# Graph layer: neighbour averaging, linear attention and routed expert feed-forward

A Trainium2 kernel in Tile, and a series of changes to it. Each change is traced through the code, then its result is given.

The kernel normalises 625 tokens, counts 20000 edges into an adjacency matrix with one-hot matmuls, and runs two neighbour-mean layers beside a linear attention. Their sum `x2` is normalised into `xfn`, scattered by expert slot into the DRAM buffer `xsd`, passed through ranked experts into `ysd`, gathered back and added to a shared expert. Most weights come from one queue, `st`, whose pieces are split into a high part by the scalar engine and a low part by a subtraction, so that three matmuls give most of the products. Large activations share six slots of the tag `big`, matmul results share eight PSUM banks, and dependencies tracked per tile order the engines and the DMAs. Adjacency counts that the packed form cannot hold, and tokens beyond an expert's capacity, go through conditional blocks.

## The inputs

The reference program's inputs, by name, type and shape:

~~~text
x: float32 [625, 1024]
src: int32 [20000]
dst: int32 [20000]
L0_gnn_W_self0: float32 [1024, 1024]
L0_gnn_W_neigh0: float32 [1024, 1024]
L0_gnn_b0: float32 [1024]
L0_gnn_W_self1: float32 [1024, 1024]
L0_gnn_W_neigh1: float32 [1024, 1024]
L0_gnn_b1: float32 [1024]
L0_mix_Wq: float32 [1024, 1024]
L0_mix_Wk: float32 [1024, 1024]
L0_mix_Wv: float32 [1024, 1024]
L0_mix_Wo: float32 [1024, 1024]
L0_mix_bo: float32 [1024]
L0_ffn_router_w: float32 [1024, 8]
L0_ffn_w1: float32 [8, 1024, 1024]
L0_ffn_w2: float32 [8, 1024, 1024]
L0_ffn_shared_gate_up: float32 [1024, 2048]
L0_ffn_shared_down: float32 [1024, 1024]
L0_ffn_shared_gate_w: float32 [1024, 1]
~~~

## The kernel

This version passes the check below. Parts that the changes do not touch are left out, as marked.

~~~python
from contextlib import ExitStack
import concourse.bass as bass
import concourse.tile as tile
from concourse import mybir
from concourse.bass import ds
from concourse._compat import with_exitstack
from concourse.masks import make_identity
F32 = mybir.dt.float32
F32R = mybir.dt.float32r
F16 = mybir.dt.float16
BF16 = mybir.dt.bfloat16
I32 = mybir.dt.int32
U32 = mybir.dt.uint32
AF = mybir.ActivationFunctionType
ALU = mybir.AluOpType
AX = mybir.AxisListType
N = 625
T = 128
NT = -(-N // T)
NP = N + 1
D = 1024
KT = D // 128
XP = NT * T
E = 20000
NG = 10
ET = 125
CH = E // (ET * NG)
EP = E // (2 * ET)
WIN = 128
SPAN = NP + WIN
BITS = 5
HW = 313
RING = 40
NE = 8
CAPS = (224, 224, 224, 160, 160, 160, 128, 128)
WIDE = 6
REG = sum(CAPS)
OVB = 8
ROWS = REG + OVB * 128
TURNED = [(half, 2 * g + u) for g in range(2) for half in range(2) for u in range(2)]
RANKS = (0, 1, 2, 6, 3, 4, 5, 7)
WARM = 20
MORE = 3
PARTS = ((0, 314), (314, 312))
EPS = 1e-5
MAGIC = 1.5 * 2.0 ** 23
def rows(t):
    return slice(0, min(T, N - t * T))
def cols(t):
    return slice(t * T, min((t + 1) * T, N))
def pieces(t):
    n = min(T, N - t * T)
    m = n // 16 * 16
    return [(slice(t * T + a, t * T + b), slice(a, b)) for a, b in ((0, m), (m, n)) if b > a]
@with_exitstack
def gps_layer(ctx: ExitStack, tc: tile.TileContext, x, src, dst,
              ws0, wn0, b0, ws1, wn1, b1, wq, wk, wv, wo, bo,
              router_w, w1, w2, sgu, sdown, sgw, out):
    nc = tc.nc
    const = ctx.enter_context(tc.tile_pool(name="const", bufs=1))
    big = ctx.enter_context(tc.tile_pool(name="big", bufs=6))
    wts = ctx.enter_context(tc.tile_pool(name="wts", bufs=3))
    tmp = ctx.enter_context(tc.tile_pool(name="tmp", bufs=5))
    small = ctx.enter_context(tc.tile_pool(name="small", bufs=4))
    psum = ctx.enter_context(tc.tile_pool(name="psum", bufs=8, space=bass.MemoryType.PSUM))
    dram = ctx.enter_context(tc.tile_pool(name="dram", bufs=1, space=bass.MemoryType.DRAM))
    def slot_t(name, dt=F32R):
        t = big.tile([128, KT, XP], dt, name=name, tag="big")
        return t
    def slot_n(name, dt=F32):
        t = big.tile([128, NT, D], dt, name=name, tag="big")
        return t
    def bank(name="ps"):
        return psum.tile([128, 512], F32, name=name, tag="ps")
    def split(srcap, hi, lo, eng=None, order=lambda ins: ins):
        return (order(nc.scalar.copy(hi, srcap)), order((eng or nc.vector).tensor_sub(lo, srcap, hi.bitcast(F32))))
    class Stream:
        def __init__(self, ahead, pair=None):
            self.pair, self.one, self.ready = pair, None, []
            self.todo, self.loaded, self.ahead, self.raw = [], 0, ahead, {}
            self.used = 0
            self.stop, self.more = None, None
        def add(self, ap):
            self.todo.append(ap)
        def load(self, upto):
            while self.loaded < min(upto, len(self.todo), self.stop or upto):
# ... lines 87 to 91 left out
                elif self.more is not None and self.loaded % 2:
                    r = self.more.tile([128, D], F32, name="wmore", tag="wmore", bufs=MORE)
                else:
                    r = wts.tile([128, D], F32, name="wraw", tag="wraw")
# ... lines 96 to 101 left out
        def next(self, eng=None, **order):
            if self.ready:
                return self.ready.pop(0)
            i = self.used
            self.used += 1
            self.load(max(i + self.ahead, i + 1))
            ap = self.todo[i]
            r = self.raw.pop(i)
            if self.pair is not None:
                hi, lo = self.pair[:, i % 2, 0, :], self.pair[:, i % 2, 1, :]
            else:
                hi = wts.tile([128, D], F32R, name="whi", tag="whi")
                lo = wts.tile([128, D], F32R, name="wlo", tag="wlo")
            split(r, hi, lo, eng, **order)
            b = ap.shape[2]
            return (hi.rearrange("p (a b) -> p a b", b=b), lo.rearrange("p (a b) -> p a b", b=b))
    st = Stream(3)
    def cols_ap(w, o):
        return w.rearrange("(k p) n -> p k n", p=128)[:, :, o * 128:(o + 1) * 128]
    def rows_ap(w, half, u):
        return w.rearrange("(k p) n -> p k n", p=128)[:, 2 * u:2 * u + 2, half * 512:(half + 1) * 512]
    def row_aps(w):
        return [rows_ap(w, half, u) for half in range(2) for u in range(4)]
    def pair_aps(w):
        v = w.rearrange("(k p) n -> p k n", p=128)
        return [v[:, 4 * g:4 * g + 4, q * 256:(q + 1) * 256] for q in range(4) for g in range(2)]
    def add_ws(w, base=0):
        for o in range(KT):
            st.add(cols_ap(w, base + o))
    def add_ts(w):
        for ap in row_aps(w):
            st.add(ap)
    add_ws(wk)
    add_ws(ws0)
    add_ts(wq)
    add_ts(wv)
    add_ts(wo)
    add_ts(wn0)
    add_ts(wn1)
    add_ts(ws1)
    for o in range(KT):
        st.add(cols_ap(sgu, o))
        st.add(cols_ap(sgu, KT + o))
    def turned_aps(w):
        return [rows_ap(w, half, u) for half, u in TURNED]
    turns, turn_v = None, {}
    def ranked(w, aps, r, i):
        if r not in turn_v:
            turn_v[r] = nc.sync.value_load(turns[0:1, r:r + 1], min_val=0, max_val=NE - 1)
        return aps(w[ds(turn_v[r], 1)].rearrange("e k n -> (e k) n"))[i]
    for r in RANKS:
        for w, aps in ((w1, pair_aps), (w2, row_aps)) if r < WIDE else ((w1, row_aps), (w2, turned_aps)):
            for i in range(8):
                st.add(lambda w=w, aps=aps, r=r, i=i: ranked(w, aps, r, i))
    st.stop = len(st.todo)
    add_ts(sdown)
    def ts_half(xh, xl, accs, first=True, last=True, step=None):
        for u in range(4):
            wh, wl = st.next()
            for t in range(NT):
                c, acc = cols(t), accs[t][rows(t), :]
                for k in range(2):
                    kt = 2 * u + k
                    f = first and kt == 0
                    s = last and kt == KT - 1
                    nc.tensor.matmul(acc, xh[:, kt, c], wh[:, k, :], start=f, stop=False)
                    nc.tensor.matmul(acc, xh[:, kt, c], wl[:, k, :], start=False, stop=False)
                    nc.tensor.matmul(acc, xl[:, kt, c], wh[:, k, :], start=False, stop=s)
            if step:
                step(u)
    def ws_tile(xh, xl, accs, parts, last=True, w=None, step=None):
        wh, wl = w or st.next()
        for kt in range(KT):
# ... lines 175 to 183 left out
    atp = at_ctx.enter_context(tc.tile_pool(name="atp", bufs=1))
    edge_ctx = ExitStack()
    edgep = edge_ctx.enter_context(tc.tile_pool(name="edgep", bufs=1))
    warm = const.tile([1, 1], F32, name="warm")
    nc.vector.memset(warm, 1.0)
    nc.scalar.activation(warm, warm, AF.Sqrt)
    ident = const.tile([128, 128], F32, name="ident")
    make_identity(nc, ident)
    iota = edgep.tile([128, HW], F16, name="iota")
    nc.gpsimd.iota(iota, pattern=[[1, HW]], base=0, channel_multiplier=0,
                   allow_small_or_imprecise_dtypes=True)
    cold = edgep.tile([128, 512], BF16, name="cold")
# ... lines 196 to 199 left out
    mid = edgep.tile([128, 1], F32, name="mid")
    nc.gpsimd.memset(mid, MAGIC)
    def stats(xt, mv, half=None, order=None):
        st6 = half if half is not None else small.tile([128, 2, 6], F32, name="bnst")
        for h in range(2):
            if half is None:
                order(nc.vector.bn_stats(st6[:mv.shape[0], h, :], xt[:, h * 512:(h + 1) * 512]))
        (order or (lambda ins: ins))(nc.vector.bn_aggr(mv, st6[:mv.shape[0]]))
    def inv_std(var, y, z, a, order=lambda ins: ins):
        order(nc.vector.tensor_scalar(a, var, EPS, None, op0=ALU.add))
        order(nc.scalar.activation(y, a, AF.Sqrt))
        order(nc.vector.reciprocal(y, y))
        order(nc.vector.tensor_mul(z, y, y))
        order(nc.vector.tensor_mul(z, z, a))
        order(nc.vector.tensor_scalar(z, z, -0.5, 1.5, op0=ALU.mult, op1=ALU.add))
        order(nc.vector.tensor_mul(y, y, z))
    def normalise(eng, yt, xt, mean, y, z):
        if eng is nc.vector:
            nc.vector.tensor_scalar(yt, xt, mean, y, op0=ALU.subtract, op1=ALU.mult)
        else:
            nc.vector.scalar_tensor_tensor(z, mean, -1.0, y, op0=ALU.mult, op1=ALU.mult)
            nc.scalar.activation(yt, xt, AF.Identity, bias=z, scale=y)
    def by_k(nat):
        return nat.rearrange("p (c k) -> p k c", k=KT)
# ... lines 224 to 234 left out
    def pad(*tiles):
        for t in tiles:
            nc.vector.memset(t[:, :, N:NP].bitcast(F32), 0.0)
    def recip(dsttile, a, scratch):
        nc.vector.reciprocal(dsttile, a)
        nc.vector.scalar_tensor_tensor(scratch, dsttile, -1.0, a, op0=ALU.mult, op1=ALU.mult)
        nc.vector.tensor_scalar(scratch, scratch, 2.0, None, op0=ALU.add)
        nc.vector.tensor_mul(dsttile, dsttile, scratch)
    xnh, xnl = slot_t("xnh"), slot_t("xnl")
    pad(xnh, xnl)
    ei = edgep.tile([EP, 2, 2 * ET], I32, name="ei")
    xts = big.tile([128, NT, D], F32, name="xts", tag="big")
    keep = tc.keep_in_program_order
    def load_x(t):
        for r, p in pieces(t):
            keep(nc.sync.dma_start(xts[p, t, :], x[r, :]))
# ... lines 251 to 257 left out
    lnv = const.tile([128, NT, 2], F32, name="lnv")
    nc.vector.memset(lnv, 1.0)
    lnt = const.tile([128, 3, NT], F32, name="lnt")
    def first_stats(t):
        stats(xts[rows(t), t, :], lnv[rows(t), t, :], order=keep)
    def first_scale(t):
        inv_std(lnv[:T, t:t + 1, 1], *(lnt[:T, i, t:t + 1] for i in range(3)), order=keep)
        keep(nc.vector.scalar_tensor_tensor(lnt[:T, 1, t:t + 1], lnv[:T, t:t + 1, 0], -1.0, lnt[:T, 0, t:t + 1],
                                            op0=ALU.mult, op1=ALU.mult))
    def first_norm(t):
        p = rows(t)
        keep(nc.scalar.activation(xts[p, t, :], xts[p, t, :], AF.Identity,
                                  bias=lnt[p, 1, t:t + 1], scale=lnt[p, 0, t:t + 1]))
    def first_turn(t):
        return to_t(xts[rows(t), t, :].rearrange("p (k c) -> p k c", c=128), t, xnh, xnl, keep, dict(order=keep))
    edges = edgep.tile([EP, 2, 2 * ET], F32, name="edges")
    edt = edgep.tile([128, 2, 2, NG, CH // 2], F32, name="edt")
    esrc, edst = edt[:ET, 0], edt[:ET, 1]
    first_dst = edgep.tile([128, NG], F32, name="first_dst")
    first_col = edgep.tile([1, NG], I32, name="first_col")
    def turn_edges():
        pse = bank("psed")[:, :4 * EP].rearrange("p (a b) -> p a b", b=EP)
        for i in range(4):
            nc.tensor.transpose(pse[:ET, i, :], edges[:, i // 2, (i % 2) * ET:(i % 2 + 1) * ET], ident[:EP, :EP])
        keep(nc.scalar.copy(edt[:ET].rearrange("p a h g j -> p (a h) (g j)"), pse[:ET]))
        psf = bank("psf")
        nc.tensor.transpose(psf[:, :EP], edges[:, 1, 0:1].to_broadcast([EP, 128]), ident[:EP, :EP])
        keep(nc.scalar.copy(first_dst, psf[:, :EP].rearrange("p (g j) -> p g j", g=NG)[:, :, 0]))
    shared = big.tile([128, 8 * NP], F32, name="shared", tag="big")
    kbuf = shared[:, 5 * NP:].rearrange("p (i s) -> p i s", s=NP)
    ksum = const.tile([128, KT], F32, name="ksum")
    krs = const.tile([128, KT], F32, name="krs")
    kscr = const.tile([128, KT], F32, name="kscr")
    def keys_back(o):
        ke = kbuf[:, o % 3, :N]
        for t0, n in ((0, NT - 1), (NT - 1, 1)):
            ps = bank("pskt").rearrange("p (a b) -> p a b", b=128)
            p = rows(t0)
            for t in range(n):
                nc.tensor.transpose(ps[p, t, :], ke[:, cols(t0 + t)], ident)
            nc.scalar.copy(knat[p, t0:t0 + n, o * 128:(o + 1) * 128], ps[p, :n, :])
    def keys_exp(o):
        ke = kbuf[:, o % 3, :N]
        mx = small.tile([128, 2], F32, name="mx")
        nc.vector.reduce_max(mx[:, 0:1], ke, axis=AX.X)
        nc.vector.tensor_scalar(mx[:, 1:2], mx[:, 0:1], -1.0, None, op0=ALU.mult)
        nc.scalar.activation(ke, ke, AF.Exp, bias=mx[:, 1:2], accum_out=ksum[:, o:o + 1])
    wks, kps = {}, [None]
    def keys_step(s):
        o, i, h = s // 4, s // 2 % 2, s % 2
        if s < 12:
            o, i = s // 2 % 3, s // 6
        if (o, i, h) == (1, 1, 0):
            wks[3] = st.next()
        if i == 0 and h == 0 and 2 < o < 2 * KT - 1:
            wks[o + 1] = st.next()
        if h == 0:
            kps[0] = bank("psk")
        wh, wl = wks[o]
        c0, n = ((0, 2 * T), (2 * T, NP - 2 * T))[i] if o < 3 else PARTS[i]
        c, ps = slice(c0, c0 + n), kps[0]
        for kt in range(4 * h, 4 * h + 4):
# ... lines 320 to 322 left out
        if h == 1:
            n = min(n, N - c0)
            if o < KT:
                nc.scalar.copy(kbuf[:, o % 3, c0:c0 + n], ps[:, :n])
            else:
                nc.scalar.activation(hself[:, o - KT, c0:c0 + n], ps[:, :n], AF.Identity,
                                     bias=b0t[:, o - KT:o - KT + 1])
    ks = [0]
    def keys_steps(n):
        for _ in range(n):
            k = ks[0]
            ks[0] += 1
            if 8 <= k < 4 * KT + 8 and k % 4 == 0:
                keys_exp((k - 8) // 4)
            if 12 <= k < 4 * KT + 12 and k % 4 == 0:
                keys_back((k - 12) // 4)
            if k < 8 * KT:
                keys_step(k)
    def keys_weights(o):
        wks[o] = st.next(nc.gpsimd, order=keep)
# ... lines 343 to 371 left out
    field = edgep.tile([128, 2, NG, CH // 2], F32, name="field")
    srow = edgep.tile([128, 2, NG, CH // 2], F32, name="srow")
    unit = edgep.tile([128, 2, NG, CH // 2], I32, name="unit")
# ... lines 375 to 383 left out
    hot = big.tile([128, RING, 2 * WIN], F16, name="hot", tag="big")
    packed = edgep.tile([128, SPAN], F32, name="packed")
    nc.gpsimd.memset(packed, 0.0)
    def one_hot(h, i, g):
        e = (slice(0, ET), i // 8, g, slice(i % 8, i % 8 + 1))
        nc.vector.tensor_scalar(h[:ET, :WIN], iota[:ET, :WIN], edst[e], None, op0=ALU.is_equal)
        return nc.vector.tensor_scalar(h[:ET, WIN:], iota[:ET, :WIN], srow[e], unit[e].bitcast(F32),
                                       op0=ALU.is_equal, op1=ALU.mult)
    pa, made, counted, hots = [None], [0], [0], []
    def one_hots(n):
        for _ in range(n):
            c = made[0]
            if c < NG * CH:
                made[0] += 1
                hots.append(one_hot(hot[:, c % RING, :], c % CH, c // CH))
    def count_chunks(n):
        for _ in range(n):
            c = counted[0]
            if c == NG * CH:
                return
            counted[0] += 1
            g, i = c // CH, c % CH
            if i == 0:
                pa[0] = bank("pa")
            h = hot[:ET, c % RING, :]
            nc.tensor.matmul(pa[0][:, :WIN], h[:, WIN:], h[:, :WIN], start=i == 0, stop=i == CH - 1)
            if i == CH - 1:
                with tc.issue_after(hots[-1].ins):
                    first_v = nc.vector.value_load(first_col[0:1, g:g + 1], min_val=0, max_val=N - 1)
                to = packed[:T, ds(first_v, WIN)]
                nc.vector.tensor_add(to, to, pa[0][:T, :WIN])
    with tc.high_priority():
        keys_steps(6)
    b0n = const.tile([KT, 128], F32, name="b0n")
    nc.gpsimd.dma_start(b0n, b0.rearrange("(k p) -> k p", p=128))
    b0t = const.tile([128, KT], F32, name="b0t")
# ... lines 420 to 422 left out
    with tc.issue_after(last[0].ins), tc.issue_after(last[1].ins):
        one_hots(RING)
    knat = slot_n("knat")
    hself = slot_t("hself", F32)
    while ks[0] < 8 * KT:
        keys_steps(1)
        count_chunks(4)
        one_hots(3 if ks[0] < 5 * KT else 4)
    ath = atp.tile([128, NT, XP], F32R, name="ath")
    degs = const.tile([128, 5, NT], F32, name="degs")
    nc.gpsimd.memset(degs, 0.0)
    two = const.tile([128, 2], F32R, name="two")
    nc.vector.memset(two.bitcast(F32), 1.0)
    def unpack():
        for s in range(NT - 1, 0, -1):
            step = 2.0 ** (BITS * (s - 2))
            part = tmp.tile([128, NP], F32, name="part", tag="tmp")
            nc.scalar.activation(part[:T], packed[:T, :NP], AF.Identity, bias=mid[:T], scale=1.0 / step)
            nc.vector.tensor_scalar(ath[:T, s, :NP], part[:T], MAGIC, None, op0=ALU.subtract)
            nc.vector.scalar_tensor_tensor(packed[:T, :NP], ath[:T, s, :NP].bitcast(F32), -step, packed[:T, :NP],
                                           op0=ALU.mult, op1=ALU.add)
        nc.scalar.activation(ath[:T, 0, :NP], packed[:T, :NP], AF.Identity, scale=2.0 ** (2 * BITS))
        nc.vector.reduce_max(degs[:T, 4, 1:2], ath[:T, NT - 1, :NP].bitcast(F32), axis=AX.X)
    def inverse_degrees():
        nc.vector.tensor_scalar(degs[:T, 1, :], degs[:T, 0, :], 1.0, None, op0=ALU.max)
        recip(degs[:T, 2, :], degs[:T, 1, :], degs[:T, 3, :])
    def degrees():
        ps = bank("psdg")
        for t in range(NT):
            for s in range(NT):
                nc.tensor.matmul(ps[rows(t), 2 * t:2 * t + 2], ath[rows(s), s, cols(t)], two[rows(s)],
                                 start=s == 0, stop=s == NT - 1)
        for a, b in ((0, NT - 1), (NT - 1, NT)):
# ... lines 456 to 458 left out
    rare = const.tile([1, 1], I32, name="rare")
    def look():
# ... lines 461 to 464 left out
        few = const.tile([1, 2], F32, name="few")
# ... lines 466 to 469 left out
    ard = dram.tile([NT * WIN, NP], F32, name="ard")
    atd = dram.tile([N, NP], F32R, name="atd")
    def recount():
        acc = tmp.tile([128, NP], F32, name="acc", tag="tmp")
        sep = tmp.tile([128, 2, HW], F32, name="sep", tag="tmp")
        ct = tmp.tile([128, HW], F32, name="ct", tag="tmp")
# ... lines 476 to 479 left out
        with tc.For_i(0, NT, 1) as r:
            nc.vector.memset(acc, 0.0)
            with tc.For_i(0, NG, 1) as g:
                ps = bank("pa")
                for i in range(CH):
                    h = tmp.tile([128, WIN + HW + 1], F16, name="hrare", tag="tmp")
# ... lines 486 to 496 left out
        for j in range(NT):
            aj = tmp.tile([128, NP], F32, name="aj", tag="tmp")
            nc.gpsimd.dma_start(aj[rows(j)], ard[cols(j), :])
            for s in range(NT):
                ps = bank("psat")
                nc.tensor.transpose(ps[rows(s), rows(j)], aj[rows(j), cols(s)], ident[rows(j), rows(j)])
                al = tmp.tile([128, T], F32R, name="al", tag="tmp")
                split(ps[rows(s), rows(j)], ath[rows(s), s, cols(j)], al[rows(s), rows(j)])
                nc.gpsimd.dma_start(atd[cols(s), cols(j)], al[rows(s), rows(j)])
        for t in range(NT):
            pt = bank("psdt")
            for s in range(NT):
                al = tmp.tile([128, T], F32R, name="al", tag="tmp")
                nc.gpsimd.dma_start(al[rows(s), rows(t)], atd[cols(s), cols(t)])
                nc.tensor.matmul(pt[rows(t), :2], ath[rows(s), s, cols(t)], two[rows(s)], start=s == 0, stop=False)
                nc.tensor.matmul(pt[rows(t), :2], al[rows(s), rows(t)], two[rows(s)], start=False, stop=s == NT - 1)
            nc.vector.tensor_copy(degs[rows(t), 0, t:t + 1], pt[rows(t), 0:1])
        inverse_degrees()
    def low_part(s):
        al = tmp.tile([128, NP], F32R, name="al", tag="tmp")
        nc.gpsimd.dma_start(al[rows(s), :N], atd[cols(s), :N])
        nc.vector.memset(al[rows(s), N:NP].bitcast(F32), 0.0)
        return al
    def inverse(t0, n):
        ps = bank("psd").rearrange("p (a b) -> p a b", b=128)
        for t in range(n):
            p = rows(t0 + t)
            nc.tensor.transpose(ps[:, t, p], degs[p, 2, t0 + t:t0 + t + 1].to_broadcast([p.stop, 128]), ident[p, p])
        c = slice(t0 * T, min((t0 + n) * T, N))
        nc.scalar.copy(dinv[:, c], ps.rearrange("p a b -> p (a b)")[:, :c.stop - c.start])
    xsd = dram.tile([ROWS, D], F32, name="xsd")
    ysd = dram.tile([ROWS, D], F32, name="ysd")
    zt = const.tile([128, 256], F32, name="zt")
    zrows = [(xsd, r) for r in range(0, ROWS, 256)] + [(ysd, r) for r in range(REG, ROWS, 256)]
    zrows = [(buf, r, min(256, ROWS - r)) for buf, r in zrows]
    def fill():
        for i, (buf, r, n) in enumerate(zrows):
            if i:
                nc.gpsimd.memset(zt, 0.0)
            else:
                nc.gpsimd.tensor_scalar(zt, hself[:, 7, :256], 0.0, 0.0, op0=ALU.max, op1=ALU.min)
            nc.gpsimd.dma_start(buf[r:r + n, :].rearrange("(p a) (c d) -> p (a c) d", p=128, d=256),
                                zt[:, None, :].to_broadcast([128, n // 32, 256]))
    fill()
    qt = slot_t("qt", F32)
    def queries_back(half, t, q):
        qf, p = q.rearrange("p h d -> p (h d)"), rows(t)
        pt = bank("psqt").rearrange("p (a b) -> p a b", b=128)
        for k in range(4):
            nc.tensor.transpose(pt[:, k, p], qf[p, k * 128:(k + 1) * 128], ident[p, p])
        nc.scalar.copy(qt[:, 4 * half:4 * half + 4, cols(t)], pt[:, :, p])
    def queries(half, accs):
        for t in range(NT):
            p = rows(t)
            ps = accs[t][p, :].rearrange("p (h d) -> p h d", d=64)
            q = tmp.tile([128, 8, 64], F32, name="q", tag="tmp")
            qm = small.tile([128, 3, 8], F32, name="qm")
            nc.vector.reduce_max(qm[p, 0, :], ps, axis=AX.X)
            nc.vector.tensor_tensor(q[p], ps, qm[p, 0, :, None].to_broadcast([p.stop, 8, 64]), op=ALU.subtract)
            nc.scalar.activation(q[p], q[p], AF.Exp)
            nc.vector.reduce_sum(qm[p, 0, :], q[p], axis=AX.X)
            recip(qm[p, 1, :], qm[p, 0, :], qm[p, 2, :])
            nc.vector.tensor_tensor(q[p], q[p], qm[p, 1, :, None].to_broadcast([p.stop, 8, 64]), op=ALU.mult)
            yield half, t, q
    unpack()
# ... lines 562 to 564 left out
    def queries_step(u):
        for a in (next(back, None), next(back, None)):
            if a:
                queries_back(*a)
        if u == 0:
            degrees()
        elif u == 1:
            look()
# ... lines 573 to 576 left out
    midp = mid_ctx.enter_context(tc.tile_pool(name="midp", bufs=1))
    dinv = midp.tile([128, NP], F32, name="dinv")
    def values_step(half, u):
        if half == 0:
            for a in (next(back, None), next(back, None)):
                if a:
                    queries_back(*a)
        elif u > 1:
            inverse(*((0, NT - 1), (NT - 1, 1))[u - 2])
# ... lines 586 to 595 left out
    cbd = midp.tile([128, KT, 128], F32, name="cbd")
# ... lines 597 to 611 left out
    for o in range(KT):
        for c0, n in PARTS:
            n = min(n, N - c0)
            ps = bank("psa")
            nc.tensor.matmul(ps[:, :n], cbd[:, o, :], qt[:, o, c0:c0 + n], start=True, stop=True)
            split(ps[:, :n], aoh[:, o, c0:c0 + n], aol[:, o, c0:c0 + n])
    bsums = big.tile([128, 2, D], F32, name="bsums", tag="big")
    bsum = bsums[:, 0, :]
    nc.gpsimd.dma_start(bsum[:T], b1[None, :].to_broadcast([T, D]))
    nc.gpsimd.dma_start(bsums[:T, 1, :], bo[None, :].to_broadcast([T, D]))
    nc.gpsimd.tensor_add(bsum[:T], bsum[:T], bsums[:T, 1, :])
    accd = dram.tile([N, D], F32, name="accd")
    for half in range(2):
        hs = slice(half * 512, (half + 1) * 512)
        accs = [bank("pso") for _ in range(NT)]
        ts_half(aoh, aol, accs)
        for t in range(NT):
            xr = tmp.tile([128, 512], F32, name="xr", tag="tmp")
            p = rows(t)
            nc.gpsimd.dma_start(xr[p], x[cols(t), hs])
            nc.gpsimd.tensor_add(xr[p], xr[p], bsum[p, hs])
            nc.vector.tensor_add(xr[p], accs[t][p, :], xr[p])
            nc.gpsimd.dma_start(accd[cols(t), hs], xr[p])
    def neighbours(xh, xl, gh, gl):
        for half in range(2):
            hs = slice(half * 512, (half + 1) * 512)
            accs = [bank("psg") for _ in range(NT)]
            ts_half(xh, xl, accs)
            for t in range(NT):
                split(accs[t][rows(t), :], gh[rows(t), t, hs], gl[rows(t), t, hs])
    g0h, g0l = slot_n("g0h", F32R), slot_n("g0l", F32R)
    neighbours(xnh, xnl, g0h, g0l)
    with tc.If(rare_v > 0, preferred_fallthrough_block=False):
        for s in range(NT):
            al = low_part(s)
            for o in range(KT):
                for c0, n in PARTS:
                    ps = bank("pslo")
                    c = slice(c0, min(c0 + n, N))
                    nc.tensor.matmul(ps[:, :n], g0h[rows(s), s, o * 128:(o + 1) * 128], al[rows(s), c0:c0 + n],
                                     start=True, stop=True)
                    lt = tmp.tile([128, NP], F32, name="lt", tag="tmp")
                    nc.vector.tensor_mul(lt[:, c], ps[:, :min(n, N - c0)], dinv[:, c])
# ... lines 655 to 657 left out
    def hidden_low(o, hr):
        nc.vector.scalar_tensor_tensor(htl[:, o, :N], hr[:, :N], 0.0, hth[:, o, :N].bitcast(F32),
                                       op0=ALU.max, op1=ALU.subtract)
    hrs = None
    for group in ((0, 1, 2), (3, 4, 5), (6, 7)):
        accs = {o: [bank("psag") for _ in PARTS] for o in group}
        def part(o, s, g, a, start=False, stop=False):
            for (c0, n), ps in zip(PARTS, accs[o]):
                nc.tensor.matmul(ps[:, :n], g[rows(s), s, o * 128:(o + 1) * 128], a[rows(s), s, c0:c0 + n],
                                 start=start, stop=stop)
        for o in group:
            part(o, 0, g0h, ath, start=True)
        for o in group:
            part(o, 0, g0l, ath)
# ... lines 672 to 674 left out
            hr = tmp.tile([128, NP], F32, name="hr", tag="tmp")
# ... lines 676 to 685 left out
    neighbours(hth, htl, g1h, g1l)
    x2 = slot_n("x2")
    for half in range(2):
        hs = slice(half * 512, (half + 1) * 512)
        accs = [bank("psx") for _ in range(NT)]
        ts_half(hth, htl, accs)
        for t in range(NT):
            p = rows(t)
            nc.gpsimd.dma_start(x2[p, t, hs], accd[cols(t), hs])
            nc.vector.tensor_add(x2[p, t, hs], accs[t][p, :], x2[p, t, hs])
    with tc.If(rare_v > 0, preferred_fallthrough_block=False):
        for s in range(NT):
            al = low_part(s)
            for t in range(NT):
                for half in range(2):
                    hs = slice(half * 512, (half + 1) * 512)
                    ps = bank("pslo")
                    p = rows(t)
                    nc.tensor.matmul(ps[p, :], al[rows(s), cols(t)], g1h[rows(s), s, hs], start=True, stop=True)
                    nc.vector.scalar_tensor_tensor(x2[p, t, hs], ps[p, :], degs[p, 2, t:t + 1], x2[p, t, hs],
                                                   op0=ALU.mult, op1=ALU.add)
    xst = const.tile([128, NT, 2, 6], F32, name="xst")
    def turn(tiles):
        for t in tiles:
            to_t(by_k(xfn[rows(t), t, :]), t, xfh, xfl, tc.keep_in_program_order)
    def last_mean(group, before=(), after={}):
        accs = {t: [bank("psm") for _ in range(2)] for t in group}
        def mean(t, s, a, g, start=False, stop=False):
            for h in range(2):
                nc.tensor.matmul(accs[t][h][rows(t), :], a[rows(s), s, cols(t)], g[rows(s), s, h * 512:(h + 1) * 512],
                                 start=start, stop=stop)
        for t in group:
            mean(t, 0, ath, g1h, start=True)
        for t in group:
            mean(t, 0, ath, g1l)
# ... lines 721 to 725 left out
            for h in range(2):
                p = rows(t)
                xh = x2[p, t, h * 512:(h + 1) * 512]
                nc.vector.scalar_tensor_tensor(xh, accs[t][h][p, :], degs[p, 2, t:t + 1], xh,
                                               op0=ALU.mult, op1=ALU.add)
                nc.vector.bn_stats(xst[p, t, h, :], xh)
            last_norm(t)
            turn(after.get(t, ()))
    xfh, xfl, xfn = slot_t("xfh"), slot_t("xfl"), slot_n("xfn")
    pad(xfh, xfl)
    def last_norm(t):
        p = rows(t)
        stats(None, lnv[p, t, :], xst[:, t])
        y, z, a = (lnt[p, i, t:t + 1] for i in range(3))
        inv_std(lnv[p, t, 1:2], y, z, a)
        normalise(nc.scalar if t < NT - 1 else nc.vector, by_k(xfn[p, t, :]),
                  x2[p, t, :].rearrange("p (k c) -> p k c", k=KT), lnv[p, t, 0:1], y, z)
    last_mean((0, 1, 2))
    last_mean((3, 4), (0,), {3: (1, 2)})
# ... lines 745 to 747 left out
    late = ctx.enter_context(tc.tile_pool(name="late", bufs=1))
    rwf = late.tile([128, KT, 10], F32, name="rwf")
# ... lines 750 to 752 left out
    rwp = late.tile([128, KT, 2, 10], F32R, name="rwp")
    rwz = late.tile([128, KT, 2, 10], F32R, name="rwz")
# ... lines 755 to 757 left out
    lgt = late.tile([20, XP], F32, name="lgt")
    nc.gpsimd.memset(lgt[:, NP:], 0.0)
    def logits():
        for c0, n in PARTS:
            ps = bank("psr")
            c = slice(c0, c0 + n)
            for kt in range(KT):
                nc.tensor.matmul(ps[:20, :n], rwp[:, kt], xfh[:, kt, c], start=kt == 0, stop=False)
                nc.tensor.matmul(ps[:20, :n], rwz[:, kt], xfl[:, kt, c], start=False, stop=kt == KT - 1)
            nc.vector.tensor_copy(lgt[:20, c], ps[:20, :n])
    SPARTS = ((0, 3 * T), (3 * T, NP - 3 * T))
    def shared_mul(o, g, u):
        for i, (c0, n) in enumerate(SPARTS):
            n = min(n, N - c0)
            sx = tmp.tile([128, 3 * T], F32, name="sgt", tag="tmp")
            nc.scalar.activation(sx[:, :n], g[i][:, :n], AF.Silu)
            nc.vector.tensor_mul(sx[:, :n], sx[:, :n], u[i][:, :n])
            split(sx[:, :n], sth[:, o, c0:c0 + n], stl[:, o, c0:c0 + n])
# ... lines 776 to 788 left out
    it8 = late.tile([128, NE], F32, name="it8")
    nc.gpsimd.iota(it8, pattern=[[1, NE]], base=0, channel_multiplier=0,
                   allow_small_or_imprecise_dtypes=True)
    onesb = late.tile([128, 128], BF16, name="onesb")
    nc.vector.memset(onesb, 1.0)
    before = late.tile([128, 128], BF16, name="before")
    jp = late.tile([128, 128], F32, name="jp")
# ... lines 796 to 798 left out
    def rt(name, *shape, dt=F32):
        return late.tile([128, *shape], dt, name=name)
# ... lines 801 to 803 left out
    def after_scatters(dma):
        for name in scatters:
            tc.add_manual_dep(dma.ins, name, mybir.DependencyInfo(
                mybir.DependencyClass.Sync, mybir.DependencyReason.DATA), reason="the rows of every token")
    def expert_load(row, n):
        xb = late.tile([128, 2 * D], F32, name="xb")
# ... lines 810 to 817 left out
    def expert_in(xb, n):
        if n == 128:
            xs = big.tile([128, 2, KT, 128], F32R, name="xs", tag="big")
# ... lines 821 to 825 left out
        else:
            xs = big.tile([128, KT, 2, n], F32R, name="xs", tag="big")
            for t0 in range(0, n // 32, 4):
# ... lines 829 to 831 left out
                for g in range(2):
                    k = slice(4 * g, 4 * g + 4)
                    raw = tmp.tile([128, 4, 32 * tb], F32, name="raw", tag="tmp")
# ... lines 835 to 838 left out
    def first(r):
        return sum(CAPS[:r])
# ... lines 841 to 843 left out
    for o in range(1, KT):
# ... lines 845 to 873 left out
        if o == 3:
# ... lines 875 to 891 left out
            ovn, ovt, over = rt("ovn", NE), rt("ovt", NE), rt("over", NE)
            nc.vector.tensor_scalar(base[:T], rank[:T], float(CAPS[0]), None, op0=ALU.mult)
            nc.vector.memset(cap[:T], float(CAPS[0]))
            for r in range(1, NE):
                less = CAPS[r - 1] - CAPS[r]
                if less:
                    nc.vector.tensor_scalar(ovt[:T], rank[:T], float(r), 0.0, op0=ALU.subtract, op1=ALU.max)
                    nc.vector.scalar_tensor_tensor(base[:T], ovt[:T], -float(less), base[:T], op0=ALU.mult, op1=ALU.add)
                    nc.vector.tensor_scalar(ovt[:T], rank[:T], float(r), None, op0=ALU.is_ge)
                    nc.vector.scalar_tensor_tensor(cap[:T], ovt[:T], -float(less), cap[:T], op0=ALU.mult, op1=ALU.add)
            nc.vector.tensor_sub(over[:T], cnt, cap[:T])
            nc.vector.tensor_scalar(ovn[:T], over[:T], 0.0, None, op0=ALU.is_gt)
            for m in range(1, 4):
                nc.vector.scalar_tensor_tensor(ovn[:T], over[:T], 128.0 * m, ovn[:T], op0=ALU.is_gt, op1=ALU.add)
            ovb = rt("ovb", NE + 1)
            nc.vector.memset(ovb, 0.0)
            for e in range(NE):
                nc.vector.tensor_add(ovb[:T, e + 1:e + 2], ovb[:T, e:e + 1], ovn[:T, e:e + 1])
            nc.vector.tensor_scalar(ovt[:T], ovb[:T, :NE], 128.0, float(REG), op0=ALU.mult, op1=ALU.add)
            nc.vector.tensor_sub(ovt[:T], ovt[:T], cap[:T])
            nc.vector.tensor_sub(ovt[:T], ovt[:T], base[:T])
            sm, sl = rt("sm", NT, NE), rt("sl", NT, NE)
            nc.vector.tensor_tensor(sm[:T], rk[:T, :NT, :], b8(cap[:T]), op=ALU.is_ge)
            nc.vector.tensor_tensor(sm[:T], sm[:T], b8(ovt[:T]), op=ALU.mult)
            nc.vector.tensor_add(sm[:T], sm[:T], rk[:T, :NT, :])
            nc.vector.tensor_tensor(sm[:T], sm[:T], b8(base[:T]), op=ALU.add)
            slot = [rt(f"slot{k}", NT, dt=I32) for k in range(2)]
            slf = rt("slf", NT)
            for k in range(2):
                nc.vector.tensor_mul(sl[:T], sm[:T], oh[k][:T])
                nc.vector.reduce_sum(slf[:T], sl[:T], axis=AX.X)
                nc.vector.tensor_copy(slot[k][:T], slf[:T])
            oe, oi = rt("oe", OVB), rt("oi", OVB + 1, dt=I32)
            for j in range(OVB):
                nc.vector.tensor_scalar(ovn[:1], ovb[:1, 1:], float(j), None, op0=ALU.is_le)
                nc.vector.reduce_sum(oe[:1, j:j + 1], ovn[:1], axis=AX.X)
            nc.vector.tensor_scalar(oi[:1, :OVB], oe[:1], float(NE - 1), None, op0=ALU.min)
            nc.vector.tensor_copy(oi[:1, OVB:], ovb[:1, NE:])
            nc.vector.tensor_tensor(above[:1], r8(rank[:1], 1), c8(it8[:1], 1), op=ALU.is_equal)
            nc.vector.tensor_tensor(above[:1], above[:1], r8(it8[:1], 1), op=ALU.mult)
            nc.vector.reduce_sum(key[:1], above[:1], axis=AX.X)
            nc.vector.tensor_copy(turns[:1], key[:1])
            for t in range(NT):
                for k in range(2):
                    sc = nc.gpsimd.indirect_dma_start(
                        out=xsd[:, :], out_offset=bass.IndirectOffsetOnAxis(ap=slot[k][rows(t), t:t + 1], axis=0),
                        in_=xfn[rows(t), t, :], in_offset=None)
                    tc.declare_no_dep(sc.ins, group="scatter", reason="every slot is written once")
                    tc.add_to_no_dep_group("scatter", sc.ins)
                    scatters.append(sc.ins.name)
        ga = [bank("psga") for _ in SPARTS]
        ws_tile(xfh, xfl, ga, SPARTS)
        up = [bank("psup") for _ in SPARTS]
# ... lines 945 to 947 left out
        shared_mul(o, ga, up)
    st.more, st.ahead = late, 3 + MORE
    def expert_wide(row, n, xs, between):
        rest = n - 128
        beside = rest <= 64
        he = big.tile([128, KT, 2 * n], F32R, name="he", tag="big")
        main, more = n + (rest if beside else 0), n + (0 if beside else 128)
        for q in range(KT // 2):
            ps = [bank("pse") for _ in range(2)]
            for g in range(2):
                wh, wl = st.next()
                for a in range(2):
                    for k in range(4):
                        kt = 4 * g + k
                        c = slice(a * 128, (a + 1) * 128)
                        def low():
                            nc.tensor.matmul(ps[a][:, :n], wl[:, k, c], xs[:, kt, 0, :], start=False, stop=False)
# ... lines 965 to 969 left out
            s = tmp.tile([128, 2, n], F32, name="set", tag="tmp")
# ... lines 971 to 982 left out
        for half in range(2):
# ... lines 984 to 998 left out
            y = tmp.tile([128, 512], F32, name="y", tag="tmp")
# ... lines 1000 to 1006 left out
    def expert_out(row, accs, half, copy):
        for b, acc in enumerate(accs):
            y = tmp.tile([128, 512], F32, name="y", tag="tmp")
            copy(y, acc)
            nc.gpsimd.dma_start(ysd[ds(row + b * 128, 128), half * 512:(half + 1) * 512], y)
    def rows_product(acc, h, u, wh, wl):
        for k in range(2):
            kt = 2 * u + k
            nc.tensor.matmul(acc, h(kt, 0), wh[:, k, :], start=kt == 0, stop=False)
            nc.tensor.matmul(acc, h(kt, 0), wl[:, k, :], start=False, stop=False)
            nc.tensor.matmul(acc, h(kt, 1), wh[:, k, :], start=False, stop=kt == KT - 1)
    def expert_narrow(row, xs, nxt, between=None):
        he = big.tile([128, 2, KT, 128], F32R, name="he", tag="big")
        s = [None, None]
        def turn(g):
            ps = bank("psht").rearrange("p (a b) -> p a b", b=128)
            for k in range(4):
                nc.tensor.transpose(ps[:, k, :], s[g][:, k * 128:(k + 1) * 128], ident)
            split(ps, he[:, 0, 4 * g:4 * g + 4, :], he[:, 1, 4 * g:4 * g + 4, :])
        for half in range(2):
# ... lines 1027 to 1032 left out
            s[half] = tmp.tile([128, 512], F32, name="set", tag="tmp")
# ... lines 1034 to 1044 left out
    for i, r in enumerate(RANKS):
# ... lines 1046 to 1050 left out
        if r < WIDE:
            xs = expert_wide(first(r), CAPS[r], xs, between)
        else:
            xs = expert_narrow(first(r), xs, st.next, between)
    st.stop = None
    st.load(st.used + st.ahead)
    st.ready = [st.next(), st.next()]
    n_over = nc.values_load(oi[0:1, OVB:OVB + 1], min_val=0, max_val=OVB)
    with tc.If(n_over > 0):
        with tc.For_i(0, n_over, 1) as j:
            ej = nc.values_load(oi[0:1, ds(j, 1)], min_val=0, max_val=NE - 1)
            row = REG + j * 128
            ovw = big.tile([128, 2, 2, D], F32R, name="ovw", tag="big")
            ov = Stream(1, pair=ovw)
            for w, aps in ((w1, row_aps), (w2, turned_aps)):
                for a in aps(w[ds(ej, 1)].rearrange("e k n -> (e k) n")):
                    ov.add(a)
            xb = expert_load(row, 128)
            ov.one = xb[:, D:]
            expert_narrow(row, expert_in(xb, 128), ov.next)
    ys = [slot_n(f"ys{k}") for k in range(2)]
    for t in range(NT):
        for k in range(2):
            nc.gpsimd.indirect_dma_start(
                out=ys[k][rows(t), t, :], out_offset=None, in_=ysd[:, :],
                in_offset=bass.IndirectOffsetOnAxis(ap=slot[k][rows(t), t:t + 1], axis=0))
    for half in range(2):
        hs = slice(half * 512, (half + 1) * 512)
        accs = [bank("psz") for _ in range(NT)]
        ts_half(sth, stl, accs)
        for t in range(NT):
            r = rows(t)
            o = x2[r, t, hs]
            for k in range(2):
                nc.vector.scalar_tensor_tensor(o, ys[k][r, t, hs], top[r, t, k:k + 1], o, op0=ALU.mult, op1=ALU.add)
            nc.vector.scalar_tensor_tensor(o, accs[t][r, :], sg[r, t:t + 1], o, op0=ALU.mult, op1=ALU.add)
            for r, p in pieces(t):
                nc.sync.dma_start(out[r, hs], x2[p, t, hs])
_INS = ['x', 'src', 'dst', 'L0_gnn_W_self0', 'L0_gnn_W_neigh0', 'L0_gnn_b0', 'L0_gnn_W_self1',
        'L0_gnn_W_neigh1', 'L0_gnn_b1', 'L0_mix_Wq', 'L0_mix_Wk', 'L0_mix_Wv', 'L0_mix_Wo', 'L0_mix_bo',
        'L0_ffn_router_w', 'L0_ffn_w1', 'L0_ffn_w2', 'L0_ffn_shared_gate_up', 'L0_ffn_shared_down',
        'L0_ffn_shared_gate_w']
_OUTS = [((N, D), 'float32')]
def kernel(**inputs):
# ... lines 1095 to 1101 left out
    for name in _INS:
        a = _np.ascontiguousarray(inputs[name])
        arrays[f"in_{name}_dram"] = a
        args.append(nc.dram_tensor(f"in_{name}_dram", a.shape, _mybir.dt.from_np(a.dtype), kind="ExternalInput").ap())
    for i, (shape, dtype) in enumerate(_OUTS):
        dt = _mybir.dt.from_np(_np.dtype(dtype))
        args.append(nc.dram_tensor(f"out_{i}_dram", shape, dt, kind="ExternalOutput").ap())
# ... lines 1109 to 1114 left out
~~~

## The check

Each version is built for the chip and then run in the instruction-level simulator with its race detector on. The run must end, and the outputs must be finite and agree with the reference within bounds. A version can fail by a data race (a PSUM bank conflict among them), a semaphore race, a deadlock, NaN or inf, wrong values, a read of memory that it has not written, or a refusal by the build. The simulator fills memory that was never written with NaN and refuses most reads of bytes that still belong to an earlier tile. Tile gives a tile its slot at its first write; tiles of one tag take their slots in the order in which the code first writes them, while other ready work may be reordered; a deadlock over slots is found when the kernel is built.

## Change 1, to the kernel above

~~~diff
--- before.py
+++ after.py
@@ -628,10 +628,12 @@
         for t in range(NT):
             xr = tmp.tile([128, 512], F32, name="xr", tag="tmp")
             p = rows(t)
-            nc.gpsimd.dma_start(xr[p], x[cols(t), hs])
+            for r, q in pieces(t):
+                nc.gpsimd.dma_start(xr[q], x[r, hs])
             nc.gpsimd.tensor_add(xr[p], xr[p], bsum[p, hs])
             nc.vector.tensor_add(xr[p], accs[t][p, :], xr[p])
-            nc.gpsimd.dma_start(accd[cols(t), hs], xr[p])
+            for r, q in pieces(t):
+                nc.gpsimd.dma_start(accd[r, hs], xr[q])
     def neighbours(xh, xl, gh, gl):
         for half in range(2):
             hs = slice(half * 512, (half + 1) * 512)
@@ -691,7 +693,8 @@
         ts_half(hth, htl, accs)
         for t in range(NT):
             p = rows(t)
-            nc.gpsimd.dma_start(x2[p, t, hs], accd[cols(t), hs])
+            for r, q in pieces(t):
+                nc.gpsimd.dma_start(x2[q, t, hs], accd[r, hs])
             nc.vector.tensor_add(x2[p, t, hs], accs[t][p, :], x2[p, t, hs])
     with tc.If(rare_v > 0, preferred_fallthrough_block=False):
         for s in range(NT):
~~~

The change splits the transfers of x into xr, of xr into accd and of accd into x2 along the row ranges that pieces(t) returns. Two things are to be checked: whether the ranges of pieces(t) together cover exactly the rows of cols(t) and the partitions of rows(t), and whether every read of accd into x2 waits for the writes of all the rows it takes.

For t from 0 to 3, `pieces(t)` has n = 128 and m = 128, so its second range is empty and is dropped. One piece of 128 rows remains, equal to `cols(t)` and `rows(t)`. For t = 4, n is 113 and m is 112. The pieces are rows 512 to 623 on partitions 0 to 111, and row 624 on partition 112. Together they are exactly `cols(4)` and `rows(4)`, with no overlap. The inner loops bind r and q, so p is still `rows(t)` when `nc.gpsimd.tensor_add(xr[p], xr[p], bsum[p, hs])` and the additions after it read all 113 partitions.

`accd` is a tile of the pool `dram`, so its accesses are tracked like those of any tile. Each read into `x2[q, t, hs]` names the same rows and the same half as one earlier write from `xr[q]`, and depends on it. The Trainium skill's page "DMA: Bandwidth & Descriptors" says that sharing a queue does not order two such transfers, while the completion semaphore does; the tracked dependency supplies that wait. The final addition into `x2[p, t, hs]` overlaps both pieces and waits for both.

Verdict: it passes the check.

Result: the version passed the check.

## Change 2, to the kernel above

~~~diff
--- before.py
+++ after.py
@@ -308,9 +308,9 @@
         if s < 12:
             o, i = s // 2 % 3, s // 6
         if (o, i, h) == (1, 1, 0):
-            wks[3] = st.next()
+            wks[3] = st.next(nc.gpsimd)
         if i == 0 and h == 0 and 2 < o < 2 * KT - 1:
-            wks[o + 1] = st.next()
+            wks[o + 1] = st.next(nc.gpsimd)
         if h == 0:
             kps[0] = bank("psk")
         wh, wl = wks[o]
@@ -426,8 +426,8 @@
     hself = slot_t("hself", F32)
     while ks[0] < 8 * KT:
         keys_steps(1)
+        one_hots(4)
         count_chunks(4)
-        one_hots(3 if ks[0] < 5 * KT else 4)
     ath = atp.tile([128, NT, XP], F32R, name="ath")
     degs = const.tile([128, 5, NT], F32, name="degs")
     nc.gpsimd.memset(degs, 0.0)
~~~

The change moves the low-part subtraction of the weights fetched in keys_step to nc.gpsimd, and in the keys loop calls one_hots(4) ahead of count_chunks(4). Two things are to be checked: whether every operand of the tensor_sub in split lies where nc.gpsimd can reach it, and whether slot c % RING of hot still holds chunk c when the matmul of count_chunks reads it.

`r` is popped from `self.raw`, filled at this stage from `wts.tile(...)`, and `whi` and `wlo` come from the same pool. `wts` is created without a space, so it lies in SBUF. `split` passes these three to `tensor_sub`, with no PSUM operand, so nc.gpsimd reaches all of them. `keys_weights` already calls `st.next(nc.gpsimd, order=keep)` with the same kinds of tile.

`hot` is one tile with RING = 40 places, and `one_hots(RING)` fills them with chunks 0 to 39 before the loop. There are NG * CH = 160 chunks. In the first pass `one_hots(4)` now writes chunks 40 to 43 into places 0 to 3, since `c % RING` is 0 to 3. Only then does `count_chunks(4)` read places 0 to 3 for chunks 0 to 3. Tracked dependencies follow this code order, so the matmul waits for the overwrite and there is no race. Every count c below 120 thus reads chunk c + 40, while counts 120 to 159 read their own. Chunks 0 to 39, 5000 edges, are never counted, chunks 120 to 159 are counted twice, and groups land in wrong windows of `packed`.

Verdict: it gives wrong values.

Result: the version gave wrong values.

~~~text
output 0 (625, 1024): relative error 1.265e-01 (under 2e-2 is asked for); farthest at (89, 54): -0.8748563528060913 for 1.9033796787261963
~~~

## Change 3, to the kernel above

~~~diff
--- before.py
+++ after.py
@@ -308,9 +308,9 @@
         if s < 12:
             o, i = s // 2 % 3, s // 6
         if (o, i, h) == (1, 1, 0):
-            wks[3] = st.next()
+            wks[3] = st.next(nc.gpsimd)
         if i == 0 and h == 0 and 2 < o < 2 * KT - 1:
-            wks[o + 1] = st.next()
+            wks[o + 1] = st.next(nc.gpsimd)
         if h == 0:
             kps[0] = bank("psk")
         wh, wl = wks[o]
~~~

The change passes nc.gpsimd to the two st.next calls in keys_step, so that split computes the low part of those weights on that engine. Two things are to be checked: whether the raw, whi and wlo operands of that tensor_sub all lie in memory nc.gpsimd can access, and whether the slots of wraw, whi and wlo are still released in an order that lets every later st.next proceed.

`split` calls `tensor_sub(lo, srcap, hi.bitcast(F32))`. Here `srcap` is a `wraw` tile and `hi` and `lo` are `whi` and `wlo`, all from `wts`, a pool created without a space and therefore in SBUF. The Trainium skill's page "PSUM — Partial Sum Buffer" bars GpSimd from PSUM, and no operand lies there. The subtraction still depends on the scalar copy into `hi`, and the matmuls still depend on `lo`, so the waits move with the engine.

Each tag has three slots. Steps 0 to 11 read `wks[0]`, `wks[1]` and `wks[2]`. The fetch of `wks[3]` at step 8 reuses the slots of `wks[0]`, last read at step 7. At step 12 `wks[4]` reuses those of `wks[1]`, last read at step 9. From o = 4 on, `wks[o + 1]` is fetched at step 4o and reuses those of `wks[o - 2]`, last read at step 4o - 5. With `ahead` at 3, `load` brings in raw i + 2 after the split of raw i - 1 was issued. Every release comes from an earlier instruction, so the subtraction on nc.gpsimd closes no circle of waits.

Verdict: it passes the check.

Result: the version passed the check.

## Change 4, on top of change 1

~~~diff
--- before.py
+++ after.py
@@ -37,6 +37,8 @@
 REG = sum(CAPS)
 OVB = 8
 ROWS = REG + OVB * 128
+SPARE = NT * T - N
+ALL = ROWS + -(-2 * SPARE // 32) * 32
 TURNED = [(half, 2 * g + u) for g in range(2) for half in range(2) for u in range(2)]
 RANKS = (0, 1, 2, 6, 3, 4, 5, 7)
 WARM = 20
@@ -524,8 +526,8 @@
             nc.tensor.transpose(ps[:, t, p], degs[p, 2, t0 + t:t0 + t + 1].to_broadcast([p.stop, 128]), ident[p, p])
         c = slice(t0 * T, min((t0 + n) * T, N))
         nc.scalar.copy(dinv[:, c], ps.rearrange("p a b -> p (a b)")[:, :c.stop - c.start])
-    xsd = dram.tile([ROWS, D], F32, name="xsd")
-    ysd = dram.tile([ROWS, D], F32, name="ysd")
+    xsd = dram.tile([ALL, D], F32, name="xsd")
+    ysd = dram.tile([ALL, D], F32, name="ysd")
     zt = const.tile([128, 256], F32, name="zt")
     zrows = [(xsd, r) for r in range(0, ROWS, 256)] + [(ysd, r) for r in range(REG, ROWS, 256)]
     zrows = [(buf, r, min(256, ROWS - r)) for buf, r in zrows]
@@ -735,6 +737,7 @@
             last_norm(t)
             turn(after.get(t, ()))
     xfh, xfl, xfn = slot_t("xfh"), slot_t("xfl"), slot_n("xfn")
+    nc.gpsimd.memset(xfn[96:, NT - 1, :], 0.0)
     pad(xfh, xfl)
     def last_norm(t):
         p = rows(t)
@@ -919,11 +922,19 @@
             nc.vector.tensor_add(sm[:T], sm[:T], rk[:T, :NT, :])
             nc.vector.tensor_tensor(sm[:T], sm[:T], b8(base[:T]), op=ALU.add)
             slot = [rt(f"slot{k}", NT, dt=I32) for k in range(2)]
-            slf = rt("slf", NT)
+            slf, token = rt("slf", NT), rt("token", 3, NT)
+            nc.gpsimd.iota(token[:, 0, :], pattern=[[T, NT]], base=0, channel_multiplier=1,
+                           allow_small_or_imprecise_dtypes=True)
+            for k in range(2):
+                nc.gpsimd.tensor_scalar(token[:, 1 + k, :], token[:, 0, :], float(N), None, op0=ALU.is_ge)
+                nc.gpsimd.tensor_scalar(slf, token[:, 0, :], float(ROWS + k * SPARE - N), None, op0=ALU.add)
+                nc.gpsimd.tensor_mul(token[:, 1 + k, :], token[:, 1 + k, :], slf)
+            nc.gpsimd.tensor_scalar(token[:, 0, :], token[:, 0, :], float(N), None, op0=ALU.is_lt)
             for k in range(2):
                 nc.vector.tensor_mul(sl[:T], sm[:T], oh[k][:T])
                 nc.vector.reduce_sum(slf[:T], sl[:T], axis=AX.X)
-                nc.vector.tensor_copy(slot[k][:T], slf[:T])
+                nc.vector.tensor_mul(slf, slf, token[:, 0, :])
+                nc.vector.tensor_add(slot[k], slf, token[:, 1 + k, :])
             oe, oi = rt("oe", OVB), rt("oi", OVB + 1, dt=I32)
             for j in range(OVB):
                 nc.vector.tensor_scalar(ovn[:1], ovb[:1, 1:], float(j), None, op0=ALU.is_le)
@@ -937,8 +948,8 @@
             for t in range(NT):
                 for k in range(2):
                     sc = nc.gpsimd.indirect_dma_start(
-                        out=xsd[:, :], out_offset=bass.IndirectOffsetOnAxis(ap=slot[k][rows(t), t:t + 1], axis=0),
-                        in_=xfn[rows(t), t, :], in_offset=None)
+                        out=xsd[:, :], out_offset=bass.IndirectOffsetOnAxis(ap=slot[k][:, t:t + 1], axis=0),
+                        in_=xfn[:, t, :], in_offset=None)
                     tc.declare_no_dep(sc.ins, group="scatter", reason="every slot is written once")
                     tc.add_to_no_dep_group("scatter", sc.ins)
                     scatters.append(sc.ins.name)
@@ -1075,8 +1086,8 @@
     for t in range(NT):
         for k in range(2):
             nc.gpsimd.indirect_dma_start(
-                out=ys[k][rows(t), t, :], out_offset=None, in_=ysd[:, :],
-                in_offset=bass.IndirectOffsetOnAxis(ap=slot[k][rows(t), t:t + 1], axis=0))
+                out=ys[k][:, t, :], out_offset=None, in_=ysd[:, :],
+                in_offset=bass.IndirectOffsetOnAxis(ap=slot[k][:, t:t + 1], axis=0))
     for half in range(2):
         hs = slice(half * 512, (half + 1) * 512)
         accs = [bank("psz") for _ in range(NT)]
~~~

The change lengthens xsd and ysd to ALL rows, clears the tail of xfn, gives spare tokens rows from ROWS on, and scatters and gathers all 128 partitions. Two things are to be checked: whether xfn can take its big slot at the memset, now ahead of pad(xfh, xfl), and whether every row of ysd that the gathers into ys read has been written.

`big` has six slots. While `last_mean` runs it still reads `x2`, `g1h` and `g1l`, so three slots serve `xfn`, `xfh` and `xfl`. The last printed use of `htl`, in `ts_half(hth, htl, accs)`, precedes the memset, so the new first write waits only on earlier work. The memset clears partitions 96 to 127 of tile 4, and `last_norm(4)` then overwrites 96 to 112. Partitions 113 to 127 stay zero and the scatters read written bytes.

REG is 1408, ROWS is 2432, SPARE is 15 and ALL is 2464. A spare token, 625 to 639, gets the index token + ROWS + k * SPARE - N: 2432 to 2446 for k = 0 and 2447 to 2461 for k = 1. `zrows` clears `ysd` from 1408 in four blocks of 256, ending at 2431. The experts' rows end just below REG, and the overflow rows `REG + j * 128` end at 2431. For t = 4 each gather therefore moves 15 never-written rows into partitions 113 to 127 of `ys[k]`. The final loop reads only `rows(t)`, so a chip's output would be unharmed, but in the simulator those rows are NaN.

Verdict: it produces NaN or inf.

Result: the version produced NaN or inf.

~~~text
NonfiniteError: ysd_1943 has 15360 nan elements, 11.71875% of the runs that the gather moves
~~~

## Change 5, on top of change 1

~~~diff
--- before.py
+++ after.py
@@ -37,6 +37,8 @@
 REG = sum(CAPS)
 OVB = 8
 ROWS = REG + OVB * 128
+SPARE = NT * T - N
+ALL = ROWS + -(-2 * SPARE // 32) * 32
 TURNED = [(half, 2 * g + u) for g in range(2) for half in range(2) for u in range(2)]
 RANKS = (0, 1, 2, 6, 3, 4, 5, 7)
 WARM = 20
@@ -524,8 +526,8 @@
             nc.tensor.transpose(ps[:, t, p], degs[p, 2, t0 + t:t0 + t + 1].to_broadcast([p.stop, 128]), ident[p, p])
         c = slice(t0 * T, min((t0 + n) * T, N))
         nc.scalar.copy(dinv[:, c], ps.rearrange("p a b -> p (a b)")[:, :c.stop - c.start])
-    xsd = dram.tile([ROWS, D], F32, name="xsd")
-    ysd = dram.tile([ROWS, D], F32, name="ysd")
+    xsd = dram.tile([ALL, D], F32, name="xsd")
+    ysd = dram.tile([ALL, D], F32, name="ysd")
     zt = const.tile([128, 256], F32, name="zt")
     zrows = [(xsd, r) for r in range(0, ROWS, 256)] + [(ysd, r) for r in range(REG, ROWS, 256)]
     zrows = [(buf, r, min(256, ROWS - r)) for buf, r in zrows]
@@ -537,6 +539,8 @@
                 nc.gpsimd.tensor_scalar(zt, hself[:, 7, :256], 0.0, 0.0, op0=ALU.max, op1=ALU.min)
             nc.gpsimd.dma_start(buf[r:r + n, :].rearrange("(p a) (c d) -> p (a c) d", p=128, d=256),
                                 zt[:, None, :].to_broadcast([128, n // 32, 256]))
+        nc.gpsimd.dma_start(ysd[ROWS:, :].rearrange("p (c d) -> p c d", d=256),
+                            zt[:ALL - ROWS, None, :].to_broadcast([ALL - ROWS, 4, 256]))
     fill()
     qt = slot_t("qt", F32)
     def queries_back(half, t, q):
@@ -919,11 +923,19 @@
             nc.vector.tensor_add(sm[:T], sm[:T], rk[:T, :NT, :])
             nc.vector.tensor_tensor(sm[:T], sm[:T], b8(base[:T]), op=ALU.add)
             slot = [rt(f"slot{k}", NT, dt=I32) for k in range(2)]
-            slf = rt("slf", NT)
+            slf, token = rt("slf", NT), rt("token", 3, NT)
+            nc.gpsimd.iota(token[:, 0, :], pattern=[[T, NT]], base=0, channel_multiplier=1,
+                           allow_small_or_imprecise_dtypes=True)
+            for k in range(2):
+                nc.gpsimd.tensor_scalar(token[:, 1 + k, :], token[:, 0, :], float(N), None, op0=ALU.is_ge)
+                nc.gpsimd.tensor_scalar(slf, token[:, 0, :], float(ROWS + k * SPARE - N), None, op0=ALU.add)
+                nc.gpsimd.tensor_mul(token[:, 1 + k, :], token[:, 1 + k, :], slf)
+            nc.gpsimd.tensor_scalar(token[:, 0, :], token[:, 0, :], float(N), None, op0=ALU.is_lt)
             for k in range(2):
                 nc.vector.tensor_mul(sl[:T], sm[:T], oh[k][:T])
                 nc.vector.reduce_sum(slf[:T], sl[:T], axis=AX.X)
-                nc.vector.tensor_copy(slot[k][:T], slf[:T])
+                nc.vector.tensor_mul(slf, slf, token[:, 0, :])
+                nc.vector.tensor_add(slot[k], slf, token[:, 1 + k, :])
             oe, oi = rt("oe", OVB), rt("oi", OVB + 1, dt=I32)
             for j in range(OVB):
                 nc.vector.tensor_scalar(ovn[:1], ovb[:1, 1:], float(j), None, op0=ALU.is_le)
@@ -937,8 +949,8 @@
             for t in range(NT):
                 for k in range(2):
                     sc = nc.gpsimd.indirect_dma_start(
-                        out=xsd[:, :], out_offset=bass.IndirectOffsetOnAxis(ap=slot[k][rows(t), t:t + 1], axis=0),
-                        in_=xfn[rows(t), t, :], in_offset=None)
+                        out=xsd[:, :], out_offset=bass.IndirectOffsetOnAxis(ap=slot[k][:, t:t + 1], axis=0),
+                        in_=xfn[:, t, :], in_offset=None)
                     tc.declare_no_dep(sc.ins, group="scatter", reason="every slot is written once")
                     tc.add_to_no_dep_group("scatter", sc.ins)
                     scatters.append(sc.ins.name)
@@ -1075,8 +1087,8 @@
     for t in range(NT):
         for k in range(2):
             nc.gpsimd.indirect_dma_start(
-                out=ys[k][rows(t), t, :], out_offset=None, in_=ysd[:, :],
-                in_offset=bass.IndirectOffsetOnAxis(ap=slot[k][rows(t), t:t + 1], axis=0))
+                out=ys[k][:, t, :], out_offset=None, in_=ysd[:, :],
+                in_offset=bass.IndirectOffsetOnAxis(ap=slot[k][:, t:t + 1], axis=0))
     for half in range(2):
         hs = slice(half * 512, (half + 1) * 512)
         accs = [bank("psz") for _ in range(NT)]
~~~

The change lengthens xsd and ysd to ALL rows, zeroes the added rows of ysd in fill, gives spare tokens rows there, and scatters and gathers all 128 partitions. Two things are to be checked: whether all 128 partitions of xfn[:, t, :] have been written when the scatters read them, and whether fill and the slot indices agree on which ysd rows serve the spare tokens.

`last_norm` writes `by_k(xfn[p, t, :])` with `p = rows(t)`. For t = 4 that is partitions 0 to 112, since 625 - 512 = 113. The scatters now take `in_=xfn[:, t, :]`, all 128 partitions, so at t = 4 they read 113 to 127, which that write leaves out. `xfn` sits in one of six `big` slots. `xnh`, `xnl`, `shared`, `hot`, `knat` and `hself` were all live in the keys loop and filled six, so whichever slot `xfn` has was used before. The bytes on those 15 partitions still belong to an earlier tile, and the first scatter of tile 4 reads them.

`fill` clears rows ROWS to ALL - 1 of `ysd`, 2432 to 2463, from 32 partitions of `zt`. The spare tokens' indices are 2432 to 2446 for k = 0 and 2447 to 2461 for k = 1, so the two agree and the gathers find zeros. Expert and overflow rows end at 2431, so on a chip the stale bytes would only reach rows of `xsd` outside that range. The simulator refuses the read itself, before any gather runs.

Verdict: it reads memory that it has not written, or goes out of bounds.

Result: the version read memory that it had not written, or went out of bounds.

~~~text
RuntimeError: Attempt to read data for sbuf tensor xfn_5495 (id: 470) accessed memory that's potentially conflicting with
  - htl_4458 (line 70, id: 402)
~~~
